# A change to a kernel

A Trainium2 kernel in raw Bass. Each change is traced through the code before it is run; then its result is given, and at the end why.

## The inputs

From the reference program:

~~~python
kernel_name = 'mk_adaln_ffn_d4_seqx_r8_0c1dc2'
~~~

The reference program's inputs, by name, type and shape:

~~~text
x: float32 [32, 32, 512]
itok_B_78_3631: int32 [32]
itok_Bx16_0_63: int32 [32, 16]
itok_B_207_1644: int32 [32]
itok_B_3_7: int32 [32]
itok_B_0_4: int32 [32]
L0_cond_log_dt: float32 [32]
L0_cond_C: float32 [32, 64, 2]
L0_cond_log_A_real: float32 [32, 64]
L0_cond_A_imag: float32 [32, 64]
L0_cond_D: float32 [32]
L0_ffn_Wg: float32 [1376, 512]
L0_ffn_Wu: float32 [1376, 512]
L0_ffn_Wd: float32 [512, 1376]
L0_ffn_ag: float32 [1376]
L0_ffn_au: float32 [1376]
L0_ffn_ad: float32 [512]
L1_cond_Wq: float32 [4096, 512]
L1_cond_Wk: float32 [1024, 512]
L1_cond_Wv: float32 [1024, 512]
L1_cond_Wo: float32 [512, 4096]
L1_cond_q_norm_w: float32 [128]
L1_cond_k_norm_w: float32 [128]
L1_cond_k_cache: float32 [64, 32, 8, 128]
L1_cond_v_cache: float32 [64, 32, 8, 128]
L1_ffn_gate_w: float32 [8, 512]
L1_ffn_gate_b: float32 [8]
L1_ffn_expert_w: float32 [8, 512, 512]
L1_ffn_expert_b: float32 [8, 512]
L2_cond_A: float32 [8, 512, 16]
L2_cond_B: float32 [8, 16, 512]
L2_ffn_W: float32 [512, 512]
L2_ffn_b: float32 [512]
L2_ffn_A: float32 [16, 16, 512]
L2_ffn_B: float32 [16, 512, 16]
L2_ffn_probs: float32 [16]
L3_cond_weight: float32 [512, 512]
L3_cond_lora_A: float32 [5, 512, 32]
L3_cond_lora_B_w: float32 [512, 32]
L3_ffn_w_gate: float32 [1376, 512]
L3_ffn_w_up: float32 [1376, 512]
L3_ffn_w_down: float32 [512, 1376]
~~~

## The kernel

This version passes the check below. Parts that the changes do not touch are left out, as marked.

~~~python
from contextlib import ExitStack
import numpy as np
import concourse.bass as bass
from concourse import mybir
F32 = mybir.dt.float32
F32R = mybir.dt.float32r
I32 = mybir.dt.int32
BF16 = mybir.dt.bfloat16
ALU = mybir.AluOpType
ACT = mybir.ActivationFunctionType
AX_X = mybir.AxisListType.X
P = 128
B, S, H = 32, 32, 512
TOK = B * S
HALF = TOK // 2
# ... lines 16 to 19 left out
LO_N, HI_N = 32, H // 32
D = 128
HQ, HK = 32, 8
REP = HQ // HK
PAGES, PSIZE, NPP = 64, 32, 16
CACHE = NPP * PSIZE
KEYS = CACHE + S
VCH = CACHE // P
GROUPS = (HQ + HK) // REP
TT = TOK // P
# ... lines 30 to 38 left out
ATT_SCALE = 1.0 / float(np.sqrt(D))
# ... lines 40 to 62 left out
def early(n, k):
    return isinstance(n, int) and n < k
def at(i, n=1):
    return bass.ds(i, n)
def f32(ap):
    return ap.bitcast(F32)
# ... lines 69 to 72 left out
    def sb(self, name, shape, dt=F32):
        return self.ctx.enter_context(self.nc.sbuf_tensor(name, shape, dt))
    def ps(self, name, shape):
        return self.ctx.enter_context(self.nc.psum_tensor(name, shape, F32))
    def sem(self, name):
        handle = self.ctx.enter_context(self.nc.semaphore(name))
        self.used.append(handle.num)
        return handle
def three_passes(nc, out, w_hi, w_lo, x_hi, x_lo, start, stop):
    nc.tensor.matmul(out, w_hi, x_hi, start=start, stop=False)
    nc.tensor.matmul(out, w_hi, x_lo, start=False, stop=False)
    return nc.tensor.matmul(out, w_lo, x_hi, start=False, stop=stop)
# ... lines 85 to 92 left out
        for part in (PI_1, PI_2, PI_3):
# ... lines 94 to 100 left out
def setup_phase(nc, d, g):
    with ExitStack() as ctx:
# ... lines 103 to 116 left out
        low = c.sb("s_low", [P, S, LO_N])
# ... lines 118 to 130 left out
        with nc.Block() as block:
            @block.sync
            def _(sp):
# ... lines 134 to 146 left out
                for n, src in enumerate(("L1_cond_q_norm_w", "L1_cond_k_norm_w")):
                    sp.dma_start(nw[:, n, :], d[src].rearrange("(a s) -> a s", a=1).to_broadcast([P, D])).then_inc(in_m, 16)
# ... lines 149 to 151 left out
                for q in range(NPP // VCH):
                    sp.dma_start(g["vpage"][q * PSIZE:(q + 1) * PSIZE, :], d["vpages"][q:q + 1, :].to_broadcast([PSIZE, B * VCH])).then_inc(in_m, 16)
# ... lines 154 to 291 left out
def conv_phase(nc, d, g, following):
    AHEAD = KT - 1
    SG = 4
# ... lines 295 to 297 left out
    with ExitStack() as ctx:
# ... lines 299 to 307 left out
        with nc.Block() as block:
# ... lines 309 to 320 left out
            def _(act):
                for t in range(steps):
                    act.wait_ge(masked, t + 1)
                    nc.scalar.activation(places(xh, t), y[t % 2][:].rearrange("p s m b -> p m s b"), ACT.Copy).then_inc(hi_done, 1)
# ... lines 325 to 329 left out
            def _(dve):
                mask = g["lmask"][:].rearrange("p (o m) b -> p o m b", o=1).to_broadcast([P, SG, KT, B])
                for t in range(steps):
# ... lines 333 to 335 left out
                    nc.vector.tensor_tensor(y[t % 2][:], acc[t % 2][:], mask, ALU.mult).then_inc(masked, 1)
                    dve.wait_ge(hi_done, t + 1)
                    nc.vector.tensor_tensor(places(xl, t), y[t % 2][:].rearrange("p s m b -> p m s b"), f32(places(xh, t)), ALU.subtract).then_inc(lo_done, 1)
# ... lines 339 to 356 left out
class WeightStream:
# ... lines 358 to 365 left out
        self.ahead = False
# ... lines 367 to 370 left out
    def high_part(self, act, t, u, i):
# ... lines 372 to 374 left out
        self.nc.scalar.activation(self.hi[u % 2], self.raw[u % 2], ACT.Copy).then_inc(self.w_hi, 1)
    def low_part(self, pool, t, u, i):
        pool.wait_ge(self.w_hi, t + 1)
        self.nc.gpsimd.tensor_tensor(self.lo[u % 2], self.raw[u % 2], f32(self.hi[u % 2]), ALU.subtract).then_inc(self.w_ready, 1)
    def to_ternary(self, dve, t, u, i):
# ... lines 380 to 383 left out
        for n, (above, below) in enumerate(self.thresholds):
# ... lines 385 to 390 left out
            self.nc.vector.scalar_tensor_tensor(self.hi[u % 2][:, cols], raw, above, sign, ALU.is_gt, ALU.subtract).then_inc(self.w_ready, 1)
# ... lines 392 to 399 left out
        self.ahead = True
# ... lines 401 to 409 left out
def gate_up_phase(nc, d, g, hh, hl, tag, w, func, gate_scale, up_scale, following, gate_room, vector_first=None, scalar_last=None):
# ... lines 411 to 413 left out
    with ExitStack() as ctx:
# ... lines 415 to 420 left out
        with nc.Block() as block:
# ... lines 422 to 426 left out
            def _(act):
                def gate(t, u, i):
# ... lines 429 to 431 left out
                    nc.scalar.activation(sg[u], acc[u][:, 0, :], func, scale=gate_scale(t)).then_inc(gated, 1)
                def step(t, u, i):
                    if not ternary:
# ... lines 435 to 438 left out
                        elif not isinstance(t, int):
# ... lines 440 to 455 left out
            def _(dve):
                def hidden(t, u, i):
# ... lines 458 to 463 left out
                    nc.vector.tensor_tensor(tl, hf, f32(th), ALU.subtract).then_inc(h_done, 1)
                    dve.wait_ge(h_done, 2 * t + 2)
                def step(t, u, i):
                    if ternary:
                        if early(t, 1):
                            if not w.ahead:
                                w.to_ternary(dve, 0, 0, 0)
                                w.to_ternary(dve, 1, 1, 0)
                        elif not isinstance(t, int):
# ... lines 473 to 488 left out
            def _(pe):
                def product(t, u, i):
# ... lines 491 to 493 left out
                    for n in range(2):
                        for k in range(KT):
                            cols = slice(n * W + k * P, n * W + (k + 1) * P)
                            for half in range(2):
                                out = acc[u][:, n, half * HALF:(half + 1) * HALF]
                                x_h, x_l = (m[:, k, half * HALF:(half + 1) * HALF] for m in (xh, xl))
# ... lines 500 to 502 left out
                                else:
                                    last = three_passes(nc, out, w.hi[u][:, cols], w.lo[u][:, cols], x_h, x_l, k == 0, k == KT - 1)
                    last.then_inc(w.used, 1)
                run_steps(pe, IT, 2, product)
def accumulate_phase(nc, d, g, tag, w, moving, finish, produce=None, load_extra=None, first=None, vector_first=None,
                     side=None, store=None, following=None, token_major=False):
    n_k, unroll, ternary = w.n_k, w.unroll, w.thresholds
    with ExitStack() as ctx:
# ... lines 511 to 515 left out
        low_on_gpsimd = [m for m in range(KT) if finish.low and finish.whole and m % 2]
        with nc.Block() as block:
            @block.sync
            def _(sp):
                def step(t, u, i):
                    if not (w.ahead and early(t, 2)):
# ... lines 522 to 533 left out
            def _(act):
# ... lines 535 to 538 left out
                if finish.high:
                    for m in range(KT):
# ... lines 541 to 544 left out
                        finish.high(m, acc[:, m, :]).then_inc(high_done, 1)
            @block.gpsimd
            def _(pool):
# ... lines 548 to 551 left out
                for m in low_on_gpsimd:
                    pool.wait_ge(high_done, m + 1)
                    finish.low(nc.gpsimd, m, acc[:, m, :]).then_inc(low_done_g, 1)
            @block.vector
            def _(dve):
# ... lines 557 to 573 left out
                def low(m):
                    if finish.low and m not in low_on_gpsimd:
                        dve.wait_ge(high_done, m + 1)
                        finish.low(nc.vector, m, acc[:, m, :]).then_inc(low_done, 1)
                for m in range(KT):
                    if finish.whole:
                        dve.wait_ge(sums, m + 1)
                        finish.whole(m, acc[:, m, :]).then_inc(whole_done, 1)
                        if m:
                            low(m - 1)
                    else:
                        low(m)
                if finish.whole:
                    low(KT - 1)
            @block.tensor
            def _(pe):
                if first:
                    first(pe, acc)
                def product(t, u, i):
# ... lines 593 to 595 left out
                    opens = isinstance(t, int) and t == 0 and not first
                    closes = isinstance(t, int) and t == n_k - 1
                    for m in range(KT):
                        cols = slice(m * P, (m + 1) * P)
                        for half in range(2):
                            out = acc[:, m, half * HALF:(half + 1) * HALF]
                            x_h, x_l = moving(t, u, i, 2 * m + half if token_major else half)
                            if token_major:
                                last = three_passes(nc, out, x_h, x_l, w.hi[u % 2], w.lo[u % 2], opens, closes)
# ... lines 605 to 607 left out
                            else:
                                last = three_passes(nc, out, w.hi[u % 2][:, cols], w.lo[u % 2][:, cols], x_h, x_l, opens, closes)
# ... lines 610 to 626 left out
class Finish:
    def __init__(self, whole=None, high=None, low=None):
        self.whole, self.high, self.low = whole, high, low
def onto_residual(nc, g, scalar, batch_major=True, split=True):
# ... lines 631 to 638 left out
    return Finish(whole=whole, high=lambda m, acc: nc.scalar.activation(xh[:, m, :], resid[:, m, :], ACT.Copy),
                  low=lambda eng, m, acc: eng.tensor_tensor(xl[:, m, :], resid[:, m, :], f32(xh[:, m, :]), ALU.subtract))
def resident(hi, lo):
    def moving(t, u, i, half):
        cols = slice(half * HALF, (half + 1) * HALF)
        if isinstance(t, int):
# ... lines 645 to 647 left out
def project_phase(nc, d, g, cache):
    xh, xl = g["xh"], g["xl"]
    W = REP * D
    V_GROUPS = HK // REP
# ... lines 652 to 655 left out
    with ExitStack() as ctx:
# ... lines 657 to 660 left out
        sq = c.sb("q_sq", [P, REP, D])
        ss, rt, rs = ([c.sb(f"q_{x}{n}", [P, REP]) for n in range(2)] for x in ("ss", "rt", "rs"))
        qn, qc, qs, qr = ([c.sb(f"q_{x}{n}", [P, REP, D]) for n in range(2)] for x in ("qn", "qc", "qs", "qr"))
        st = [c.sb(f"q_st{n}", [P, BPT, REP, S]) for n in range(2)]
        vs = [c.sb(f"q_vs{n}", [P, W]) for n in range(2)]
        eps = c.sb("q_eps", [P, 1])
        acc = [c.ps(f"q_acc{n}", [P, REP, D]) for n in range(ACC)]
        tp = [c.ps(f"q_tp{n}", [P, REP, P]) for n in range(2)]
# ... lines 669 to 678 left out
        def rotary_steps(eng, step):
            for slot in range(2):
                for tile in range(TT):
                    step(slot, slot, tile, slot * TT + tile, 0)
            with eng.Fori(1, HK // 2) as i:
                for slot in range(2):
                    for tile in range(TT):
                        step(i * 2 + slot, slot, tile, i * (2 * TT) + (slot * TT + tile), 0)
# ... lines 687 to 689 left out
        with nc.Block() as block:
            @block.sync
            def _(sp):
                def load(grp, slot):
                    sp.dma_start(raw[slot][:], d["w1_qkv"][at(grp)].rearrange("o p (k m) -> (o p) k m", k=KT)).then_inc(w_in[slot], 16)
                load(0, 0)
                load(1, 1)
                cache.load_keys(sp, 0, 0)
                def step(grp, slot, tile, n, table):
                    if tile == 1 and not (isinstance(grp, int) and grp + 2 >= n_groups):
                        sp.wait_ge(w_ready, (grp + 1) * KT)
                        load(grp + 2, slot)
# ... lines 702 to 713 left out
            def weight_piece(grp, tile):
                return tile - 1 if 1 <= tile <= KT and not (isinstance(grp, int) and grp + 1 >= n_groups) else None
            @block.gpsimd
            def _(pool):
                def low_part(grp, slot, k):
                    pool.wait_ge(w_hi, grp * KT + k + 1)
                    nc.gpsimd.tensor_tensor(wl[slot][:, k], raw[slot][:, k], f32(wh[slot][:, k]), ALU.subtract).then_inc(w_ready, 1)
                def step(grp, slot, tile, n, table):
# ... lines 722 to 725 left out
                    tab = g["rope_c"][:, table, tile, :].rearrange("p (o n) -> p o n", o=1).to_broadcast([P, REP, D])
                    nc.gpsimd.tensor_tensor(qc[u][:], qn[u][:], tab, ALU.mult).then_inc(cosed, 1)
                    k = weight_piece(grp, tile)
                    if k is not None:
                        low_part(grp + 1, 1 - slot, k)
                for k in range(KT):
                    low_part(0, 0, k)
                cache.take_rows(pool, 0, 0)
                for j in range(VCH):
                    cache.load_values(0, j)
# ... lines 736 to 739 left out
            def _(act):
                act.wait_ge(eps_set, 1)
                def high_part(grp, slot, k):
                    if k == 0:
                        act.wait_ge(w_in[slot], (grp - slot) * 8 + 16)
                        if not early(grp, 2):
                            act.wait_ge(done, (grp - 1) * TT)
                    nc.scalar.activation(wh[slot][:, k], raw[slot][:, k], ACT.Copy).then_inc(w_hi, 1)
                def evacuate(n, u):
# ... lines 749 to 751 left out
                    nc.scalar.activation(st[u][:].rearrange("p b r s -> p r b s"),
                                         tp[u][:].rearrange("p r (b s) -> p r b s", b=BPT), ACT.Copy).then_inc(staged, 1)
                def step(grp, slot, tile, n, table):
# ... lines 755 to 762 left out
                    if k is not None:
                        high_part(grp + 1, 1 - slot, k)
# ... lines 765 to 767 left out
                    nc.scalar.activation(rt[u][:], ss[u][:], ACT.Sqrt, bias=eps[:], scale=1.0 / D).then_inc(rooted, 1)
# ... lines 769 to 775 left out
                for n in range(NV):
# ... lines 777 to 779 left out
                    nc.scalar.activation(vs[n % 2][:], acc[n % ACC][:].rearrange("p r d -> p (r d)"), ACT.Copy).then_inc(v_staged, 1)
            @block.vector
            def _(dve):
                nc.vector.memset(eps[:], RMS_EPS).then_inc(eps_set, 1)
                hd = D // 2
# ... lines 785 to 802 left out
                def step(grp, slot, tile, n, table):
# ... lines 804 to 815 left out
                    nc.vector.tensor_tensor(qn[u][:], acc[tile % ACC][:], rs[u][:].rearrange("p (r o) -> p r o", o=1).to_broadcast([P, REP, D]),
# ... lines 817 to 820 left out
                    for half in range(2):
                        tab = g["rope_s"][:, table, tile, half * hd:(half + 1) * hd].rearrange("p (o n) -> p o n", o=1).to_broadcast([P, REP, hd])
# ... lines 823 to 827 left out
            def _(pe):
                pe.wait_ge(row_sums, 1)
                nc.tensor.matmul(p_tot[:, 0:3], ones[:], tot[:], start=True, stop=True).then_inc(totals, 1)
                def project(grp, slot, tile, n):
                    if tile == 0:
                        pe.wait_ge(w_ready, (grp + 1) * KT)
                    if not early(n, ACC):
                        if isinstance(n, int) and n >= NQ + ACC:
# ... lines 836 to 838 left out
                    for k in range(KT):
                        rows = slice(tile * P, (tile + 1) * P)
                        last = three_passes(nc, acc[tile % ACC][:].rearrange("p r d -> p (r d)"), xh[:, k, rows], xl[:, k, rows],
                                            wh[slot][:, k], wl[slot][:, k], k == 0, k == KT - 1)
                    last.then_inc(done, 1)
                def transpose(n, u):
# ... lines 845 to 847 left out
                    for r in range(REP):
                        last = nc.tensor.transpose(tp[u][:, r, :], qr[u][:, r, :], g["ident"][:])
                    last.then_inc(turned, 1)
                def step(grp, slot, tile, n, table):
                    project(grp, slot, tile, n)
# ... lines 853 to 859 left out
class CacheLoads:
    def __init__(self, nc, c, d, g):
        self.nc, self.d, self.g = nc, d, g
        self.keys = [c.sb("a_kb0", [P, NPP, HK, PSIZE])]
        self.values = [c.sb("a_vb0", [P, VCH, HK * D])]
        self.rows = [c.sb(f"a_vidx{n}", [P, VCH], I32) for n in range(2)]
        self.k_in, self.v_in = ([c.sem(f"att_{x}{n}") for n in range(2)] for x in ("k_in", "v_in"))
        self.rows_taken, self.gate = c.sem("att_rows_taken"), c.sem("att_gate_pool")
    def second_slot(self, c):
        self.keys.append(c.sb("a_kb1", [P, NPP, HK, PSIZE]))
        self.values.append(c.sb("a_vb1", [P, VCH, HK * D]))
    def load_keys(self, sp, b, s, slot_free=None):
        pages = self.nc.values_load_multi_w_load_instructions(
            self.g["bt"][0:1, bass.ds(b * NPP, NPP)], engines=[mybir.EngineType.SP], min_val=0, max_val=PAGES - 1,
            skip_runtime_bounds_check_because="the block table names pages of the cache")[1]
        if slot_free:
            slot_free()
        for j in range(NPP):
            sp.dma_start(self.keys[s][:, j].rearrange("p h k -> p (h k)"),
                         self.d["kT_pages"][bass.ds(pages[j], 1)].rearrange("o p f -> (o p) f")).then_inc(self.k_in[s], 16)
    def take_rows(self, pool, b, s):
        self.nc.gpsimd.tensor_copy(self.rows[s][:], self.g["vrow"][:, bass.ds(b * VCH, VCH)]).then_inc(self.rows_taken, 1)
        pool.wait_ge(self.rows_taken, b + 1)
        pool.sem_inc(self.gate, 1)
    def load_values(self, s, j):
        self.nc.gpsimd.indirect_dma_start(self.values[s][:, j, :], None, self.d["v_rows"],
                                          bass.IndirectOffsetOnAxis(ap=self.rows[s][:, j:j + 1], axis=0)).then_inc(self.v_in[s], 16)
def attention_phase(nc, d, g, cache):
    G = REP * S
    assert G == P
    with ExitStack() as ctx:
        c = Core(nc, ctx)
        cache.second_slot(c)
        kb, vb, k_in, v_in = cache.keys, cache.values, cache.k_in, cache.v_in
        qk = [c.sb(f"a_qk{n}", [P, GROUPS, G]) for n in range(2)]
        vn = [c.sb(f"a_vn{n}", [S, HK * D]) for n in range(2)]
        mask = [c.sb(f"a_mask{n}", [P, KEYS]) for n in range(2)]
# ... lines 897 to 904 stand in the diff
        tpm = [c.ps(f"a_tpm{n}", [P, VCH, G]) for n in range(2)]
        tpn = c.ps("a_tpn", [S, 2, G])
        oo = c.ps("a_oo", [P, 2, G])
        length_taken = c.sem("att_length_taken")
        qk_in, vn_in, stored = ([c.sem(f"att_{x}{n}") for n in range(2)] for x in ("qk_in", "vn_in", "stored"))
# ... lines 910 to 915 stand in the diff
        TOP = NPP // 4
        def unit_steps(eng, step):
            for u in range(TURN):
                step(u, u, 0, True)
            with eng.Fori(1, B // 2 - 1) as i:
                for u in range(TURN):
                    step(i * TURN + u, u, i, True)
# ... lines 923 to 928 stand in the diff
            return (n + by, u + by, i) if u + by < TURN else (n + by, u + by - TURN, i + 1)
        with nc.Block() as block:
            @block.sync
# ... lines 932 to 939 stand in the diff
                    sp.dma_start(g["o_scr"][at(b)].rearrange("o p r -> (o p) r"), ob[s][:].rearrange("p h r -> p (h r)")).then_inc(stored[s], 16)
                load(0, 0)
                load(1, 1)
                with sp.Fori(1, B // 2) as i:
                    for s in range(2):
                        load(i * 2 + s, s)
                        store(i * 2 + (s - 2), s)
                for s in range(2):
                    store(B - 2 + s, s)
                    sp.wait_ge(stored[s], 16 * (B // 2))
            @block.gpsimd
            def _(pool):
# ... lines 952 to 997 stand in the diff
                        act.wait_ge(normed, n - 1)
                    v = u % 2
# ... lines 1000 to 1012 stand in the diff
                    dve.wait_ge(mixed, n + 1)
# ... lines 1014 to 1024 stand in the diff
                    dve.wait_ge(length_taken, b + 1)
                    if not early(b, 2):
# ... lines 1027 to 1037 stand in the diff
                    if h == 0:
                        dve.wait_ge(masked, i * 2 + s + 1)
                    dve.wait_ge(scored, n + 1)
# ... lines 1041 to 1087 stand in the diff
                def mix(n, u, s, h, i):
                    v = u % 2
                    if h == 0:
                        pe.wait_ge(v_in[s], (i + 1) * (16 * VCH))
# ... lines 1092 to 1107 stand in the diff
                    step(u, u, 0)
                with pe.Fori(1, B // 2) as i:
# ... lines 1110 to 1118 stand in the diff
        c = Core(nc, ctx)
        ring = [c.sb(f"wo_o{n}", [P, B, P]) for n in range(2)]
        mh, ml = ([c.sb(f"wo_{x}{n}", [P, TOK], F32R) for n in range(2)] for x in ("mh", "ml"))
        o_in = [c.sem(f"wo_o_in{n}") for n in range(2)]
        def load_extra(sp, t, u, i, made):
            if u % REP:
                return
            s = u // REP
            if not early(t, 2 * REP):
                sp.wait_ge(made, (t - REP) * 2)
            sp.dma_start(ring[s][:], g["o_scr"][:, :, bass.ds(t * S, P)].rearrange("b p r -> p b r")).then_inc(o_in[s], 16)
        def produce(dve, t, u, i, made):
            s, r = u // REP, u % REP
            if r == 0:
                dve.wait_ge(o_in[s], (i + 1) * 16)
            src = ring[s][:, :, r * S:(r + 1) * S]
            hi, lo = (m[u % 2][:].rearrange("p (b s) -> p b s", b=B) for m in (mh, ml))
            nc.vector.tensor_copy(hi, src).then_inc(made, 1)
            dve.wait_ge(made, t * 2 + 1)
            nc.vector.tensor_tensor(lo, src, f32(hi), ALU.subtract).then_inc(made, 1)
        def moving(t, u, i, tile):
            cols = slice(tile * P, (tile + 1) * P)
            return mh[u % 2][:, cols], ml[u % 2][:, cols]
        copied = Finish(high=lambda m, acc: nc.scalar.activation(xt[:, 2 * m:2 * m + 2, :].rearrange("p t f -> p (t f)"), acc, ACT.Copy))
        accumulate_phase(nc, d, g, "wo", w, moving, copied, produce=produce, load_extra=load_extra, token_major=True)
class LowRankWeights:
    PARTS = (("w2_b", KT * P), ("w3_la", KT * 2 * P), ("w3_wb", (KT + 2) * H))
    def __init__(self, nc, kept):
        self.hi = [kept.sb(f"lr_hi_{n}", [P, w], F32R) for n, w in self.PARTS]
        self.lo = [kept.sb(f"lr_lo_{n}", [P, w], F32R) for n, w in self.PARTS]
        self.fold_hi, self.fold_lo = kept.sb("lr_fold_hi", [P, H], F32R), kept.sb("lr_fold_lo", [P, H], F32R)
    def stage(self, c):
        self.a = c.sb("lr_a", [P, KT, P])
        self.fa = c.sb("lr_fa", [P, KT, 2 * P])
        self.wb = c.sb("lr_wb", [P, KT + 2, H])
        self.mixed = c.sb("lr_mixed", [P, 2, P])
# ... lines 1155 to 1165 left out
def route_phase(nc, d, g, xt, slot_of, tile_expert, x_slots, lr, probs, old_semaphores):
    E = EXPERTS
    with ExitStack() as ctx:
# ... lines 1169 to 1171 left out
        before, ones = c.sb("r_before", [P, P]), c.sb("r_ones", [P, P])
# ... lines 1173 to 1177 left out
        mx, taken, slot = (c.sb(f"r_{x}", [P, TT]) for x in ("mx", "taken", "slot"))
# ... lines 1179 to 1189 left out
        with nc.Block() as block:
# ... lines 1191 to 1203 left out
            def _(pe):
# ... lines 1205 to 1211 left out
                for half in range(2):
                    pe.wait_ge(x_even, 2 * half + 2)
                    pe.wait_ge(x_odd, 2 * half + 2)
                    cols = slice(half * HALF, (half + 1) * HALF)
# ... lines 1216 to 1234 left out
                for j in range(2):
                    last = nc.tensor.matmul(p_fold[:], lr.mixed[:, j, :], lr.wb[:, KT + j, :], start=False, stop=j == 1)
                last.then_inc(folding, 1)
            @block.vector
            def _(dve):
# ... lines 1240 to 1272 left out
                first = start[:, 0:E].rearrange("p (o e) -> p o e", o=1).to_broadcast([P, TT, E])
                chain(nc.vector.scalar_tensor_tensor(place[:], first, float(P), place[:], ALU.mult, ALU.add))
                tt(place[:], place[:], sel[:], ALU.mult)
                chain(nc.vector.reduce_sum(slot[:], place[:], AX_X))
                nc.vector.tensor_copy(slot_of[:], slot[:]).then_inc(placed, 1)
# ... lines 1278 to 1282 left out
                for j in range(2):
                    tsc(lr.mixed[:, j, :], p_fold[:, j * P:(j + 1) * P], probs[:, j:j + 1], None, ALU.mult, ALU.bypass)
                dve.sem_inc(weighted, 1)
                dve.wait_ge(fold_hi, 1)
                nc.vector.tensor_tensor(lr.fold_lo[:], p_fold[:], f32(lr.fold_hi[:]), ALU.subtract).then_inc(fold_lo, 1)
            @block.scalar
            def _(act):
                for t in range(0, TT, 2):
                    act.wait_ge(turned, t + 1)
                    nc.scalar.activation(x_t[:, :, t * P:(t + 1) * P], px[0][:], ACT.Copy).then_inc(x_even, 1)
                for half in range(2):
                    cols = slice(half * HALF, (half + 1) * HALF)
                    act.wait_ge(products, half + 1)
                    nc.scalar.activation(z_t[:, cols], pz_t[:, cols], ACT.Copy).then_inc(moved, 1)
                for n in range(len(lr.PARTS)):
                    act.wait_ge(lr.part_in[n], 16)
                    nc.scalar.activation(lr.hi[n][:], lr.raw[n][:], ACT.Copy).then_inc(part_hi, 1)
                act.wait_ge(folding, 1)
                nc.scalar.activation(lr.fold_hi[:], p_fold[:], ACT.Copy).then_inc(fold_hi, 1)
            @block.gpsimd
            def _(pool):
# ... lines 1304 to 1308 left out
                for n in range(len(lr.PARTS)):
                    pool.wait_ge(part_hi, n + 1)
                    nc.gpsimd.tensor_tensor(lr.lo[n][:], lr.raw[n][:], f32(lr.hi[n][:]), ALU.subtract).then_inc(part_lo, 1)
def expert_phase(nc, d, g, slots, tile_expert, x_slots, y_slots):
    W = KT * H
    PIECES = [slice(h * W // 2, (h + 1) * W // 2) for h in range(2)]
    CUT = W // 8
    with ExitStack() as ctx:
# ... lines 1317 to 1322 left out
        xh, xl = ([part[n].rearrange("p (k s) -> p k s", k=KT) for n in range(2)] for part in (slots.hi, slots.lo))
        px = [c.ps(f"e_px{n}", [P, KT, P]) for n in range(2)]
        py = [c.ps(f"e_py{n}", [P, H]) for n in range(2)]
# ... lines 1326 to 1333 left out
        with nc.Block() as block:
# ... lines 1335 to 1352 left out
            def _(act):
                def high_parts(t, u, i):
                    for h, piece in enumerate(PIECES):
# ... lines 1356 to 1358 left out
                        nc.scalar.activation(wh[u][:, piece], raw[u][:, piece], ACT.Copy).then_inc(w_hi, 1)
                    act.wait_ge(turned, t + 1)
                    nc.scalar.activation(xh[u], px[u][:], ACT.Copy).then_inc(x_hi, 1)
                run_steps(act, SLOT_TILES, 2, high_parts)
            @block.gpsimd
            def _(pool):
                def low_part(t, u, i):
                    for h, piece in enumerate(PIECES):
                        cols = slice(piece.start, piece.start + CUT)
                        pool.wait_ge(w_hi, t * 2 + (h + 1))
                        nc.gpsimd.tensor_tensor(wl[u][:, cols], raw[u][:, cols], f32(wh[u][:, cols]), ALU.subtract).then_inc(w_lo_g, 1)
# ... lines 1370 to 1378 left out
            def _(dve):
# ... lines 1380 to 1388 left out
                def step(t, u, i):
                    for h, piece in enumerate(PIECES):
                        cols = slice(piece.start + CUT, piece.stop)
                        dve.wait_ge(w_hi, t * 2 + (h + 1))
                        nc.vector.tensor_tensor(wl[u][:, cols], raw[u][:, cols], f32(wh[u][:, cols]), ALU.subtract).then_inc(w_lo, 1)
                    dve.wait_ge(x_hi, t + 1)
                    nc.vector.tensor_tensor(xl[u], px[u][:], f32(xh[u]), ALU.subtract).then_inc(x_lo, 1)
# ... lines 1396 to 1400 left out
            def _(pe):
                def product(t, u):
# ... lines 1403 to 1405 left out
                    for k in range(KT):
                        cols = slice(k * H, (k + 1) * H)
# ... lines 1408 to 1410 left out
                        last = three_passes(nc, py[u][:], xh[u][:, k, :], xl[u][:, k, :], wh[u][:, cols], wl[u][:, cols], k == 0, k == KT - 1)
# ... lines 1412 to 1424 left out
def collect_phase(nc, g, slot_of, y_slots):
    resid, xh, xl = g["resid"], g["xh"], g["xl"]
    with ExitStack() as ctx:
# ... lines 1428 to 1432 left out
        def low_part(eng, t):
            cols = slice(t * P, (t + 1) * P)
            return eng.tensor_tensor(xl[:, :, cols], resid[:, :, cols], f32(xh[:, :, cols]), ALU.subtract)
        with nc.Block() as block:
# ... lines 1437 to 1453 left out
            def _(dve):
                for t in range(TT):
                    cols = slice(t * P, (t + 1) * P)
# ... lines 1457 to 1462 left out
            def _(act):
                for t in range(TT):
                    cols = slice(t * P, (t + 1) * P)
                    act.wait_ge(added, t + 1)
                    nc.scalar.activation(xh[:, :, cols], resid[:, :, cols], ACT.Copy).then_inc(x_hi, 1)
def low_rank_phase(nc, d, g, lr, bias, following):
    xh, xl, resid = g["xh"], g["xl"], g["resid"]
    (b_hi, b_lo), (a_hi, a_lo), (w_hi, w_lo) = (lr.parts(n) for n in range(3))
    halves = [slice(n * HALF, (n + 1) * HALF) for n in range(2)]
    LAST = (2, 3, 0, 1)
    with ExitStack() as ctx:
# ... lines 1474 to 1481 left out
        with nc.Block() as block:
# ... lines 1483 to 1486 left out
            def _(pe):
                for cols in halves:
                    for k in range(KT):
                        last = three_passes(nc, acc[:, 0, cols], b_hi[:, k, :], b_lo[:, k, :], xh[:, k, cols], xl[:, k, cols], k == 0, k == KT - 1)
                    last.then_inc(down_sums, 1)
                for n, cols in enumerate(halves):
                    pe.wait_ge(down_lo, n + 1)
                    for m in range(KT):
                        rows = slice(m * P, (m + 1) * P)
                        three_passes(nc, acc[:, m, cols], lr.fold_hi[:, rows], lr.fold_lo[:, rows], lh[:, 0, cols], ll[:, 0, cols],
                                     True, True).then_inc(up_sums, 1)
                for n, cols in enumerate(halves):
                    for j in range(2):
                        for k in range(KT):
                            pe.wait_ge(x_lo_odd if k % 2 else x_lo_even, n * 2 + k // 2 + 1)
                            last = three_passes(nc, acc[:, j, cols], a_hi[:, k, j * P:(j + 1) * P], a_lo[:, k, j * P:(j + 1) * P],
                                                xh[:, k, cols], xl[:, k, cols], k == 0, k == KT - 1)
                        last.then_inc(low_sums, 1)
                for m in LAST:
                    rows = slice(m * P, (m + 1) * P)
                    for n, cols in enumerate(halves):
                        if m < 2:
                            pe.wait_ge(low_masked, n * 2 + m + 1)
                        for k in range(KT):
                            three_passes(nc, acc[:, m, cols], w_hi[:, k, rows], w_lo[:, k, rows], xh[:, k, cols], xl[:, k, cols], k == 0, False)
                pe.wait_ge(low_lo, 4)
                for m in LAST:
                    rows = slice(m * P, (m + 1) * P)
                    for cols in halves:
                        for j in range(2):
                            last = three_passes(nc, acc[:, m, cols], w_hi[:, KT + j, rows], w_lo[:, KT + j, rows], lh[:, j, cols], ll[:, j, cols], False, j == 1)
                        last.then_inc(out_sums, 1)
            @block.vector
            def _(dve):
                def masked(j, cols, mask, n):
                    mk = mask[:, n * B // 2:(n + 1) * B // 2].rearrange("p (b o) -> p b o", o=1).to_broadcast([P, B // 2, S])
                    return nc.vector.tensor_tensor(hf[:, j, cols].rearrange("p (b s) -> p b s", s=S), acc[:, j, cols].rearrange("p (b s) -> p b s", s=S), mk, ALU.mult)
                for n, cols in enumerate(halves):
# ... lines 1525 to 1527 left out
                    nc.vector.tensor_tensor(ll[:, 0, cols], hf[:, 0, cols], f32(lh[:, 0, cols]), ALU.subtract).then_inc(down_lo, 1)
                for n, cols in enumerate(halves):
                    def x_low(m):
                        dve.wait_ge(x_hi, n * KT + m + 1)
                        nc.vector.tensor_tensor(xl[:, m, cols], resid[:, m, cols], f32(xh[:, m, cols]), ALU.subtract).then_inc(x_lo_even, 1)
# ... lines 1533 to 1537 left out
                for n, cols in enumerate(halves):
                    for j in range(2):
# ... lines 1540 to 1542 left out
                        nc.vector.tensor_tensor(ll[:, j, cols], hf[:, j, cols], f32(lh[:, j, cols]), ALU.subtract).then_inc(low_lo, 1)
                following.ahead_ternary(dve)
                for n in range(2 * KT):
                    m, cols = LAST[n // 2], halves[n % 2]
                    dve.wait_ge(out_hi, n + 1)
                    nc.vector.tensor_tensor(xl[:, m, cols], acc[:, m, cols], f32(xh[:, m, cols]), ALU.subtract).then_inc(out_lo, 1)
            @block.scalar
            def _(act):
                for n, cols in enumerate(halves):
                    act.wait_ge(down_masked, n + 1)
                    nc.scalar.activation(lh[:, 0, cols], hf[:, 0, cols], ACT.Copy).then_inc(down_hi, 1)
                for n, cols in enumerate(halves):
                    for m in range(KT):
                        act.wait_ge(added, n * KT + m + 1)
                        nc.scalar.activation(xh[:, m, cols], resid[:, m, cols], ACT.Copy).then_inc(x_hi, 1)
                for n, cols in enumerate(halves):
                    for j in range(2):
                        act.wait_ge(low_masked, n * 2 + j + 1)
                        nc.scalar.activation(lh[:, j, cols], hf[:, j, cols], ACT.Copy).then_inc(low_hi, 1)
                for n in range(2 * KT):
                    m, cols = LAST[n // 2], halves[n % 2]
                    act.wait_ge(out_sums, n + 1)
                    nc.scalar.activation(xh[:, m, cols], acc[:, m, cols], ACT.Copy).then_inc(out_hi, 1)
            @block.gpsimd
            def _(pool):
                for n, cols in enumerate(halves):
                    for m in (1, 3):
                        pool.wait_ge(x_hi, n * KT + m + 1)
                        nc.gpsimd.tensor_tensor(xl[:, m, cols], resid[:, m, cols], f32(xh[:, m, cols]), ALU.subtract).then_inc(x_lo_odd, 1)
def program(nc, d, out, upto=99):
    Core.used.clear()
    with ExitStack() as ctx:
# ... lines 1575 to 1642 left out
        if upto > 1:
            cache = CacheLoads(nc, ca, d, g)
# ... lines 1645 to 1680 left out
    both = np.stack([tiles_of(w.T, KT, IT * P) for w in (wg, wu)])
# ... lines 1682 to 1686 left out
def layouts(i):
# ... lines 1688 to 1717 left out
    low = np.concatenate([i["L3_cond_lora_B_w"].T] * LABELS)
# ... lines 1719 to 1751 left out
~~~

## The check

Each version is built for the chip and then run in the instruction-level simulator with its race detector on. The run must end, and the outputs must be finite and agree with the reference within bounds. A version can fail by a data race, a semaphore race, a deadlock, NaN or inf, wrong values, a read of memory that it has not written, or a refusal by the build. The simulator fills memory that was never written with NaN and refuses most reads of bytes that still belong to an earlier tile. The race detector takes semaphore waits and drains, with what follows from them, as order. Queue order serves between TensorE's matmuls and transposes, except in the row-tile case below; on another engine it does not order a compute instruction's write after an earlier compute instruction's read, whatever the distance. It also counts as data races, when nothing orders them, two engines on one PSUM bank and 32-partition quadrant, reads included; two matmuls from different row tiles of one tiling mode into one bank and quadrant; and two Pool instructions in which different Q7 cores both read or both write the same 16 partitions, the cores being counted from each operand's start partition. A wait on an engine's compute instruction covers its earlier compute instructions. Most reads of SBUF or PSUM bytes last written under another tensor's name are refused, padding included.

## Change 1, to the kernel above

~~~diff
--- before.py
+++ after.py
@@ -897,8 +897,8 @@
         length = [c.sb(f"a_length{n}", [P, 1]) for n in range(2)]
         ob = [c.sb(f"a_ob{n}", [P, HK, G]) for n in range(2)]
         sm, pr, pn = ([c.sb(f"a_{x}{n}", [P, KEYS]) for n in range(2)] for x in ("sm", "pr", "pn"))
-        ptm, ptn = [c.sb(f"a_ptm{n}", [P, VCH, G]) for n in range(2)], [c.sb(f"a_ptn{n}", [S, G]) for n in range(2)]
-        kh, kl = ([c.sb(f"a_k{x}{n}", [P, NPP, PSIZE], F32R) for n in range(2)] for x in ("h", "l"))
+        ptm, ptn = [c.sb(f"a_ptm{n}", [P, VCH, G]) for n in range(4)], [c.sb(f"a_ptn{n}", [S, G]) for n in range(4)]
+        kh, kl = ([c.sb(f"a_k{x}{n}", [P, KEYS], F32R) for n in range(2)] for x in ("h", "l"))
         qh, ql = ([c.sb(f"a_q{x}{n}", [P, G], F32R) for n in range(2)] for x in ("h", "l"))
         mx, den, rc = (c.sb(f"a_{x}", [P, 2]) for x in ("mx", "den", "rc"))
         sc = [c.ps(f"a_sc{n}", [P, 1024]) for n in range(2)]
@@ -910,6 +910,7 @@
         o_moved, gate_dve = c.sem("att_o_moved"), c.sem("att_gate_dve")
         masked, scored, shifted, exped, inverse, normed, turned, moved_m, moved_n, mixed = (
             c.sem(f"att_{n}") for n in ("masked", "scored", "shifted", "exped", "inverse", "normed", "turned", "moved_m", "moved_n", "mixed"))
+        small_high, small_low = c.sem("att_small_high"), c.sem("att_small_low")
         high, low, low_g = (c.sem(f"att_{n}") for n in ("high", "low", "low_gpsimd"))
         NU = B * HK
         TURN = 2 * HK
@@ -923,6 +924,10 @@
             last = B // 2 - 1
             for u in range(TURN):
                 step(last * TURN + u, u, last, u < TURN - 2)
+        def pages(part, first, last):
+            return part[:, first * PSIZE:last * PSIZE].rearrange("p (j k) -> p j k", k=PSIZE)
+        FRONT = HALF - CACHE // 2
+        SCORES = slice(FRONT, FRONT + KEYS)
         def final(n):
             return isinstance(n, int) and n == NU - 1
         def ahead(n, u, i, by):
@@ -932,8 +937,10 @@
             def _(sp):
                 def load(b, s):
                     if not early(b, 1):
-                        cache.load_keys(sp, b, s, None if early(b, 2) else lambda: sp.wait_ge(mixed, (b - 1) * HK))
+                        cache.load_keys(sp, b, s, None if early(b, 2) else lambda: sp.wait_ge(scored, (b - 1) * HK))
                     sp.dma_start(qk[s][:], g["qk_scr"][at(b)].rearrange("o p g r -> (o p) g r")).then_inc(qk_in[s], 16)
+                    if not early(b, 2):
+                        sp.wait_ge(mixed, (b - 1) * HK)
                     sp.dma_start(vn[s][:], g["v_scr"][bass.ds(b * S, S), :]).then_inc(vn_in[s], 16)
                 def store(b, s):
                     sp.wait_ge(o_moved, (b + 1) * HK)
@@ -952,46 +959,45 @@
                 def low_keys(n, u, i):
                     v, slot, h = u % 2, u // HK, u % HK
                     pool.wait_ge(high, n + 1)
-                    nc.gpsimd.tensor_tensor(kl[v][:, 0:TOP], kb[slot][:, 0:TOP, h, :], f32(kh[v][:, 0:TOP]), ALU.subtract).then_inc(low_g, 1)
+                    nc.gpsimd.tensor_tensor(pages(kl[v], 0, TOP), kb[slot][:, 0:TOP, h, :], f32(pages(kh[v], 0, TOP)), ALU.subtract).then_inc(low_g, 1)
                 def step(n, u, i, more):
                     v, h, s = u % 2, u % HK, u // HK
-                    if h == 2 and not early(n, HK) and not (isinstance(n, int) and n >= NU - HK):
+                    if h == 3 and not early(n, HK) and not (isinstance(n, int) and n >= NU - HK):
                         if u < HK:
                             pool.wait_ge(mixed, i * TURN)
                             cache.take_rows(pool, i * 2 + 1, 1)
                         else:
                             pool.wait_ge(mixed, i * TURN + HK)
                             cache.take_rows(pool, i * 2 + 2, 0)
-                    if not final(n):
-                        low_keys(*ahead(n, u, i, 1))
                     pool.wait_ge(inverse, n + 1)
                     if not early(n, 2):
                         pool.wait_ge(turned, n - 1)
                     pool.sem_inc(cache.gate, 1)
                     nc.gpsimd.tensor_scalar(pn[v][:], pr[v][:], rc[:, v:v + 1], 1.0, ALU.mult, ALU.mult).then_inc(normed, 1)
-                    if 2 <= h < 2 + VCH and not early(n, HK) and not (isinstance(n, int) and n >= NU - HK):
-                        cache.load_values(1 - s, h - 2)
-                low_keys(0, 0, 0)
+                    if 3 <= h < 3 + VCH and not early(n, HK) and not (isinstance(n, int) and n >= NU - HK):
+                        cache.load_values(1 - s, h - 3)
+                    if more:
+                        low_keys(*ahead(n, u, i, 2))
+                for n in range(2):
+                    low_keys(n, n, 0)
                 cache.take_rows(pool, 1, 1)
                 for j in range(VCH):
                     cache.load_values(1, j)
                 unit_steps(pool, step)
             @block.scalar
             def _(act):
-                def move_main(n, u):
+                def move_main(n, q):
                     act.wait_ge(turned, n + 1)
-                    if not early(n, 2):
-                        act.wait_ge(mixed, n - 1)
-                    nc.scalar.activation(ptm[u][:], tpm[u][:], ACT.Copy).then_inc(moved_m, 1)
+                    if not early(n, 4):
+                        act.wait_ge(mixed, n - 3)
+                    nc.scalar.activation(ptm[q][:], tpm[q % 2][:], ACT.Copy).then_inc(moved_m, 1)
                 def high_parts(n, u, i):
                     v, slot, h = u % 2, u // HK, u % HK
                     if h == 0:
                         act.wait_ge(k_in[slot], (i + 1) * (16 * NPP))
-                        act.wait_ge(qk_in[slot], (i + 1) * 16)
                     if not early(n, 2):
                         act.wait_ge(scored, n - 1)
-                    nc.scalar.activation(qh[v][:], qk[slot][:, h, :], ACT.Copy)
-                    nc.scalar.activation(kh[v][:], kb[slot][:, :, h, :], ACT.Copy).then_inc(high, 1)
+                    nc.scalar.activation(pages(kh[v], 0, NPP), kb[slot][:, :, h, :], ACT.Copy).then_inc(high, 1)
                 def step(n, u, i, more):
                     act.wait_ge(shifted, n + 1)
                     if not early(n, 2):
@@ -1000,13 +1006,13 @@
                     nc.scalar.activation(pr[v][:], sm[v][:], ACT.Exp, bias=mx[:, v:v + 1], scale=-1.0,
                                          accum_out=den[:, v:v + 1]).then_inc(exped, 1)
                     if not early(n, 1):
-                        move_main(n - 1, 1 - v)
+                        move_main(n - 1, (u - 1) % 4)
                     if more:
                         high_parts(*ahead(n, u, i, 2))
                 for n in range(2):
                     high_parts(n, n, 0)
                 unit_steps(act, step)
-                move_main(NU - 1, 1)
+                move_main(NU - 1, (NU - 1) % 4)
             @block.vector
             def _(dve):
                 def move_out(n, v, s, h):
@@ -1014,11 +1020,11 @@
                     if h == 0 and not early(n, 2 * HK):
                         dve.wait_ge(stored[s], (n - s * HK))
                     nc.vector.tensor_copy(ob[s][:, h, :], oo[:, v, :]).then_inc(o_moved, 1)
-                def move_new(n, v):
+                def move_new(n, q):
                     dve.wait_ge(turned, n + 1)
-                    if not early(n, 2):
-                        dve.wait_ge(mixed, n - 1)
-                    nc.vector.tensor_copy(ptn[v][:], tpn[:, v, :]).then_inc(moved_n, 1)
+                    if not early(n, 4):
+                        dve.wait_ge(mixed, n - 3)
+                    nc.vector.tensor_copy(ptn[q][:], tpn[:, q % 2, :]).then_inc(moved_n, 1)
                 def take_length(b, s):
                     nc.vector.tensor_copy(length[s][:], g["lens"][:, 1, at(b)]).then_inc(length_taken, 1)
                 def make_mask(b, s):
@@ -1027,11 +1033,24 @@
                         dve.wait_ge(shifted, (b - 1) * HK)
                     dve.sem_inc(gate_dve, 1)
                     nc.vector.tensor_scalar(mask[s][:], g["keyidx"][:], length[s][:], NEG, ALU.is_ge, ALU.mult).then_inc(masked, 1)
-                def low_parts(n, u, i):
+                def low_keys(n, u, i):
                     v, slot, h = u % 2, u // HK, u % HK
                     dve.wait_ge(high, n + 1)
-                    nc.vector.tensor_tensor(ql[v][:], qk[slot][:, h, :], f32(qh[v][:]), ALU.subtract)
-                    nc.vector.tensor_tensor(kl[v][:, TOP:], kb[slot][:, TOP:, h, :], f32(kh[v][:, TOP:]), ALU.subtract).then_inc(low, 1)
+                    nc.vector.tensor_tensor(pages(kl[v], TOP, NPP), kb[slot][:, TOP:, h, :], f32(pages(kh[v], TOP, NPP)), ALU.subtract).then_inc(low, 1)
+                def queries_and_new(n, u, i):
+                    h, slot = u % HK, u // HK
+                    return u % 2, qk[slot][:, h, :], qk[slot][:, HK + h // REP, (h % REP) * S:(h % REP + 1) * S]
+                def small_highs(n, u, i):
+                    v, queries, new = queries_and_new(n, u, i)
+                    if u % HK == 0:
+                        dve.wait_ge(qk_in[u // HK], (i + 1) * 16)
+                    nc.vector.tensor_copy(qh[v][:], queries)
+                    nc.vector.tensor_copy(kh[v][:, CACHE:KEYS], new).then_inc(small_high, 1)
+                def small_lows(n, u, i):
+                    v, queries, new = queries_and_new(n, u, i)
+                    dve.wait_ge(small_high, n + 1)
+                    nc.vector.tensor_tensor(ql[v][:], queries, f32(qh[v][:]), ALU.subtract)
+                    nc.vector.tensor_tensor(kl[v][:, CACHE:KEYS], new, f32(kh[v][:, CACHE:KEYS]), ALU.subtract).then_inc(small_low, 1)
                 def step(n, u, i, more):
                     v, s, h = u % 2, u // HK, u % HK
                     next_batch = not (isinstance(n, int) and n >= NU - HK)
@@ -1041,47 +1060,56 @@
                     if not early(n, 2):
                         dve.wait_ge(exped, n - 1)
                     dve.sem_inc(gate_dve, 1)
-                    nc.vector.tensor_tensor_reduce(out=sm[v][:], in0=sc[v][:, 0:KEYS], in1=mask[s][:], scale=-ATT_SCALE, scalar=3e38,
+                    nc.vector.tensor_tensor_reduce(out=sm[v][:], in0=sc[v][:, SCORES], in1=mask[s][:], scale=-ATT_SCALE, scalar=3e38,
                                                    op0=ALU.add, op1=ALU.min, accum_out=mx[:, v:v + 1]).then_inc(shifted, 1)
                     if not final(n):
-                        low_parts(*ahead(n, u, i, 1))
+                        low_keys(*ahead(n, u, i, 1))
+                    if more:
+                        small_highs(*ahead(n, u, i, 2))
                     dve.wait_ge(exped, n + 1)
                     if not early(n, 2):
                         dve.wait_ge(normed, n - 1)
                     nc.vector.reciprocal(rc[:, v:v + 1], den[:, v:v + 1]).then_inc(inverse, 1)
-                    if not early(n, 2):
-                        w = u - 2 if u >= 2 else u + 2 * HK - 2
-                        move_out(n - 2, v, w // HK, w % HK)
+                    if more:
+                        small_lows(*ahead(n, u, i, 2))
+                    if not early(n, 3):
+                        w = (u - 3) % TURN
+                        move_out(n - 3, w % 2, w // HK, w % HK)
                     if not early(n, 1):
-                        move_new(n - 1, 1 - v)
+                        move_new(n - 1, (u - 1) % 4)
                     if next_batch and h == 4:
                         take_length(i * 2 + (s + 1), 1 - s)
                     if next_batch and h == 5:
                         make_mask(i * 2 + (s + 1), 1 - s)
                 take_length(0, 0)
                 make_mask(0, 0)
-                low_parts(0, 0, 0)
+                for n in range(2):
+                    small_highs(n, n, 0)
+                    small_lows(n, n, 0)
+                low_keys(0, 0, 0)
                 unit_steps(dve, step)
-                move_out(NU - 2, 0, 1, HK - 2)
-                move_new(NU - 1, 1)
-                move_out(NU - 1, 1, 1, HK - 1)
+                move_new(NU - 1, (NU - 1) % 4)
+                for u in range(TURN - 3, TURN):
+                    move_out(NU - TURN + u, u % 2, 1, u % HK)
             @block.tensor
             def _(pe):
                 def score(n, u, s, h, i):
                     v = u % 2
                     pe.wait_ge(low, n + 1)
+                    pe.wait_ge(small_low, n + 1)
                     pe.wait_ge(low_g, n + 1)
                     if not early(n, 2):
                         pe.wait_ge(shifted, n - 1)
-                    new = qk[s][:, HK + h // REP, (h % REP) * S:(h % REP + 1) * S]
-                    three_passes(nc, sc[v][:, 0:CACHE].rearrange("p (j k) -> p j k", k=PSIZE), qh[v][:], ql[v][:], kh[v][:], kl[v][:], True, True)
-                    nc.tensor.matmul(sc[v][:, CACHE:KEYS], qk[s][:, h, :], new, start=True, stop=True).then_inc(scored, 1)
+                    for keys in (slice(0, HALF - FRONT), slice(HALF - FRONT, KEYS)):
+                        last = three_passes(nc, sc[v][:, FRONT + keys.start:FRONT + keys.stop], qh[v][:], ql[v][:], kh[v][:, keys], kl[v][:, keys], True, True)
+                    last.then_inc(scored, 1)
                 def turn(n, u):
                     v = u % 2
                     pe.wait_ge(normed, n + 1)
                     if not early(n, 2):
                         pe.wait_ge(moved_m, n - 1)
-                        pe.wait_ge(moved_n, n - 1)
+                    if not early(n, 1):
+                        pe.wait_ge(moved_n, n)
                     for j in range(VCH):
                         nc.tensor.transpose(tpm[v][:, j, :], pn[v][:, j * P:(j + 1) * P], g["ident"][:])
                     nc.tensor.transpose(tpn[:, v, :], pn[v][:, CACHE:KEYS], g["ident"][:]).then_inc(turned, 1)
@@ -1092,16 +1120,16 @@
                         pe.wait_ge(vn_in[s], (i + 1) * 16)
                     pe.wait_ge(moved_m, n + 1)
                     pe.wait_ge(moved_n, n + 1)
-                    if not early(n, 2):
-                        pe.wait_ge(o_moved, n - 1)
+                    if not early(n, 1):
+                        pe.wait_ge(o_moved, n)
                     for j in range(VCH):
-                        nc.tensor.matmul(oo[:, v, :], vb[s][:, j, h * D:(h + 1) * D], ptm[v][:, j, :], start=j == 0, stop=False)
-                    nc.tensor.matmul(oo[:, v, :], vn[s][:, h * D:(h + 1) * D], ptn[v][:], start=False, stop=True).then_inc(mixed, 1)
+                        nc.tensor.matmul(oo[:, v, :], vb[s][:, j, h * D:(h + 1) * D], ptm[u % 4][:, j, :], start=j == 0, stop=False)
+                    nc.tensor.matmul(oo[:, v, :], vn[s][:, h * D:(h + 1) * D], ptn[u % 4][:], start=False, stop=True).then_inc(mixed, 1)
                 def step(u, n, i):
                     score(n, u, u // HK, u % HK, i)
-                    if not early(n, 2):
-                        w = u - 2 if u >= 2 else u + 2 * HK - 2
-                        mix(n - 2, w, w // HK, w % HK, i if u >= 2 else i - 1)
+                    if not early(n, 3):
+                        w = (u - 3) % TURN
+                        mix(n - 3, w, w // HK, w % HK, i if u >= 3 else i - 1)
                     if not early(n, 1):
                         turn(n - 1, u + 1)
                 for u in range(2 * HK):
@@ -1110,9 +1138,9 @@
                     for u in range(2 * HK):
                         step(u, i * (2 * HK) + u, i)
                 last = B // 2 - 1
-                mix(NU - 2, 2 * HK - 2, 1, HK - 2, last)
                 turn(NU - 1, 1)
-                mix(NU - 1, 2 * HK - 1, 1, HK - 1, last)
+                for u in range(TURN - 3, TURN):
+                    mix(NU - TURN + u, u, 1, u % HK, last)
 def output_projection(nc, d, g, w, xt):
     assert H == HALF
     with ExitStack() as ctx:
~~~

### Trace

1. The diff, hunk by hunk.
   - Buffers: `ptm`/`ptn` go from 2 to 4 slots. `kh`/`kl` become flat `[P, KEYS]`.
   - Semaphores `small_high` and `small_low` are new.
   - Helper `pages` is added, and `FRONT`, `SCORES` place the scores in `sc`.
   - SP: the key reload waits on `scored`; a `mixed` wait now stands only before the `vn` load.
   - Pool: `low_keys` runs two units ahead, after `pn`; value gathers move to h = 3..6.
   - ACT: `qh` and its `qk_in` wait go; `move_main` uses four slots.
   - DVE: `small_highs` and `small_lows` are added; `move_out` lags by 3.
   - PE: score is split at 256 keys, `mix` lags by 3, the `moved_n`/`o_moved` waits tighten, and the tail is redrawn.

2. Shapes and banks. HALF = 512 and CACHE = 512, so FRONT = 256 and SCORES = 256:800, 544 columns like `mask` and `sm`. The key slices 0:256 and 256:544 write `sc` columns 256:512 and 512:800. Each `sc` is 4 KiB, two banks, and the old 0:512 write already needed bank alignment, so neither matmul crosses a bank. Each slice opens with `True` in its own bank, so no `first_mm` clears another open group. Columns 0:256 are never written; does anything read them? The DVE reads only `sc[v][:, SCORES]`. Closed.

3. Operand legality. `tensor_copy(qh[v][:], queries)` writes F32R on VectorE from SBUF, the form `tensor_copy(hi, src)` also has. Pool touches only SBUF: `kl`, `kb`, `kh`. `pages(kl[v], 0, TOP)` is 128 contiguous columns viewed `[P,4,32]`, matching `kb[slot][:, 0:TOP, h, :]`. The DVE takes pages 4..16, columns 128:512, and `small_lows` takes 512:544. All 544 columns of `kl` and `kh` are written before `score`.

4. Does `score(n)` wait for every part? It waits `low`, `small_low`, `low_g`, each n+1. `low` follows `high`, so ACT's `kh` pages are covered. The `qh` and `ql` writes carry no increment, but the following `kh` and `kl` tail instructions do, and a wait on an engine's compute instruction covers its earlier compute instructions. `small_lows` waits `small_high, n + 1` before reading, so VectorE's same-engine read after write has a semaphore, one of the cures that the Trainium skill's VectorE page names.

5. Reuse of `qh`, `kh`, `kl`. In DVE step n, `small_highs(n+2)` overwrites the slot read by score(n); the step begins with `dve.wait_ge(scored, n + 1)`. Score(n) itself waited `small_low`, so the DVE's older reads are ordered too. ACT `high_parts(n+2)` waits `scored >= n+1`. Pool `low_keys(n+2)` has no `scored` wait of its own: can it overwrite `kl` under score(n)? It waits `high >= n+3`, which follows that ACT wait. DVE `low_keys(n+1)` writes the slot of score(n-1), already behind `scored`. No hole.

6. SP loads. For b = 2, keys and qk wait `scored >= 8`. Readers of `kb[0]` (ACT, DVE, Pool) and `qk[0]` (now DVE only) all precede those scores through `low`, `low_g`, `small_low`. `vn` waits `mixed >= 8`, after its last reader. For b = 1 both slots are fresh. The removed ACT `qk_in` wait reappears on the DVE at `u % HK == 0`: unit 16 waits `qk_in[0] >= 32` with i+1 = 2. A further load of that slot cannot be issued before that wait has passed, so no foreign increment can meet it.

7. Four-slot buffers. `move_main(n-1, (u-1) % 4)`: at n = 16, u = 0 the slot is 3, and 15 % 4 = 3; `tpm[1]` matches 15 % 2. Overwriting slot q waits `mixed >= n-3` for unit n, covering unit n-4. `mix` reads `ptm[u % 4]` with w = 13 for n-3 = 13: slot 1, correct. `ptn` follows the same count. At the last unit, (NU-1) % 4 = 3 and the tail `mix` with u = 15 reads slot 3.

8. PSUM collisions in shared banks. Both halves of `tpn` may share a bank, as may those of `oo`. `turn(n)` now waits `moved_n >= n`, so every earlier read of `tpn` is over. `mix(n)` waits `o_moved >= n`, so every earlier read of `oo` is over. The skill's PSUM page counts column-disjoint reads as collisions, so this matters. Could `tpn` and `oo` share a bank? Before the change `turn(n-1)` and DVE `move_out(n-2)` were unordered, so a shared bank would already have raced; neither size changes. `tpm` keeps a 2 KiB bank per slot, and `moved_m >= n-1` frees it.

9. Deadlock, a middle trip, PE step n = 20. Score 20 needs `low_g` 21 (Pool step 18), `small_low` 21 (DVE step 18), `low` 21 (DVE step 19). Mix 17 needs `moved_m`, `moved_n` 18 (steps 18) and `o_moved` 17: move_out(16) in DVE step 19, which waits mix(16) in PE step 19. Turn 19 needs `normed` 20 (Pool step 19) and `moved_n` 19: move_new(18) in DVE step 19, after turn(18) in PE step 19. Every need points to an earlier position. DVE step 20 then waits `mixed >= 18`, mix(17), already placed before turn(19).

10. Batch edges. Pool at n = 19 (u = 3, i = 1) waits `mixed >= 16`, met by mix(15) in PE step 18, which needs `low_g` only up to 19, from Pool step 16. At n = 11 it waits `mixed >= 8`, mix(7) in PE step 10. Gathers at h = 3..6 use j = 0..3, all VCH chunks; mix(24) waits for them in PE step 27, after Pool steps 19..22. `take_rows` numbers run 1, 2 (n = 11), 3 (n = 19), in order. The old gathers were awaited by `mix`, so `rows` and `vb` are free.

11. DVE `move_out` at n-3 = 16 waits `stored[0] >= 16`. Store(0) follows load(2) on SP, whose waits are 8 scores and 8 mixes; no circle. With n-3 = 24, s = 1, the value 24-8 = 16 is right.

12. Ends. PE's last loop step does mix(252), turn(254). The tail does turn(255), then mix 253..255 with n = 240+u. DVE tail: move_new(255), then move_out 253..255. Mix(254) needs move_out(253), which comes after move_new(255), fed by turn(255), issued first. `more` is false for the last two units, so totals reach 256 for `high`, `low_g`, `small_low`; `low_keys(255)` on the DVE is issued in step 254.

13. Space. Growth per partition is 2*2048 + 2*512 + 4*128 = 5632 bytes. The total cannot be formed, because lines that allocate the long-lived tensors are left out. Two more semaphores are likewise small against the 256 on the core, of which some are reserved.

14. Weighing. No unordered pair, unwritten byte or circular wait emerged. The riskiest new access is Pool's `kl[v]` write two units ahead, without its own `scored` wait; `pool.wait_ge(high, n + 1)` closes it through ACT's `act.wait_ge(scored, n - 1)`. The remaining doubt is SBUF room and unprinted lines. The forecast is a pass.

Verdict before the run: it passes the check (chance of passing: 87 in 100).

### Result

The version passed the check.

## Why change 1 passed

A near version failed with a data race:

~~~text
PsumBankConflict: PSUM bank conflict (core 0): PE WRITE(a_tpn) and the earlier DVE READ(a_tpn) both use PSUM bank 6, partitions 0-31, and nothing orders them: the earlier instruction is DVE instruction #718 and engine PE is only synchronized with DVE instructions through #715.
Prior Instruction I-6242 : DVE TensorCopy wait:S[att_turned]>=1 out=[dt.float32@a_ptn0_set:[[128, 32], [1, 128]]] in=[dt.float32@a_tpn_set:[[256, 32], [1, 128]]]  update:S[att_moved_n]++1
[cut]
~~~

From that version to this one (the hunks that bear on the fault; 5 others are left out):

~~~diff
--- before.py
+++ after.py
@@ -1074,6 +1078,4 @@
                     if not early(n, 1):
                         move_new(n - 1, (u - 1) % 4)
-                    if more:
-                        small_lows(*ahead(n, u, i, 2))
                     if next_batch and h == 4:
                         take_length(i * 2 + (s + 1), 1 - s)
@@ -1107,5 +1109,6 @@
                     if not early(n, 2):
                         pe.wait_ge(moved_m, n - 1)
-                        pe.wait_ge(moved_n, n - 1)
+                    if not early(n, 1):
+                        pe.wait_ge(moved_n, n)
                     for j in range(VCH):
                         nc.tensor.transpose(tpm[v][:, j, :], pn[v][:, j * P:(j + 1) * P], g["ident"][:])
~~~

The place most easily broken is the pair of one-bank PSUM tensors, `tpn` and `oo`: each holds both slots side by side, so PE writing one half collides with the DVE reading the other. The rule is the message's: two engines on one bank and quadrant must be ordered. The PSUM page says the same, disjoint columns included.

Here `turn(n)` runs `pe.wait_ge(moved_n, n)`, so `move_new(n-1)` has finished reading before the transpose into `tpn[:, v, :]`. The near version had `pe.wait_ge(moved_n, n - 1)`, which covers only `move_new(n-2)`. Its message shows that gap: PE writes `a_tpn` in bank 6 while DVE #718, the `a_ptn0` copy that waits `att_turned` >= 1, is unordered, and PE is synchronized only through #715. That is `move_new(0)` against, likely, `turn(1)`.

The kernel before the change also waited only `n - 1`. There `mix(n - 2)` stood before `turn(n - 1)` in PE's step and waited `moved_n >= n - 1`, which is `moved_n >= k` for turn k. Delaying `mix` to n - 3 removed that cover. `mix` has the matching line `pe.wait_ge(o_moved, n)` for `oo`; the near version's wait there is not printed.

On a chip. No chip run of this version is shown, and a pass in the simulator leaves that open.

The trace in hindsight. The forecast was right. Step 8 decided it: "`turn(n)` now waits `moved_n >= n`, so every earlier read of `tpn` is over", and likewise for `oo`.

Step 3 is false at "the DVE takes pages 4..16": `TOP:` to NPP is pages 4 to 15, though its columns 128:512 are right.

Recounted and sound: 5632 bytes of growth, the `stored[0] >= 16` wait, and slot 3 for unit 15.

Step 2 inferred bank alignment of `sc` from the old 0:512 write, and step 13 left the SBUF total open because allocations are left out; the pass settles both for the build and simulator.

To carry over. When a consumer is delayed in a software pipeline, list the waits it supplied to later instructions on its queue; where two slots share a PSUM bank, check that each PE write still waits for the other slot's latest read.
